# A change to a kernel

A Trainium2 kernel in Tile. Each change is traced through the code before it is run; then its result is given, and at the end why.

## The inputs

The reference program's inputs, by name, type and shape:

~~~text
x: float32 [4, 96, 64, 64]
L0_conv_ln_g: float32 [2, 96]
L0_conv_ln_b: float32 [2, 96]
L0_conv_in_w: float32 [2, 96, 384]
L0_conv_conv_w: float32 [2, 192, 4]
L0_conv_conv_b: float32 [2, 192]
L0_conv_xproj_w: float32 [2, 192, 38]
L0_conv_dt_w: float32 [2, 6, 192]
L0_conv_dt_b: float32 [2, 192]
L0_conv_A_log: float32 [2, 192, 16]
L0_conv_Dp: float32 [2, 192]
L0_conv_out_w: float32 [2, 192, 96]
L0_conv_gp_w: float32 [96, 96]
L0_conv_gp_b: float32 [96]
L0_conv_fus_w: float32 [96, 192]
L0_conv_fus_b: float32 [96]
L0_conv_bn_g: float32 [96]
L0_conv_bn_b: float32 [96]
L1_conv_norm_w: float32 [96]
L1_conv_in_proj_w: float32 [643, 96]
L1_conv_conv_w: float32 [448, 4]
L1_conv_conv_b: float32 [448]
L1_conv_dt_bias: float32 [3]
L1_conv_A_log: float32 [3]
L1_conv_D: float32 [3]
L1_conv_gnorm_w: float32 [192]
L1_conv_out_proj_w: float32 [96, 192]
L2_conv_ln_g: float32 [2, 96]
L2_conv_ln_b: float32 [2, 96]
L2_conv_in_w: float32 [2, 96, 384]
L2_conv_conv_w: float32 [2, 192, 4]
L2_conv_conv_b: float32 [2, 192]
L2_conv_xproj_w: float32 [2, 192, 38]
L2_conv_dt_w: float32 [2, 6, 192]
L2_conv_dt_b: float32 [2, 192]
L2_conv_A_log: float32 [2, 192, 16]
L2_conv_Dp: float32 [2, 192]
L2_conv_out_w: float32 [2, 192, 96]
L2_conv_gp_w: float32 [96, 96]
L2_conv_gp_b: float32 [96]
L2_conv_fus_w: float32 [96, 192]
L2_conv_fus_b: float32 [96]
L2_conv_bn_g: float32 [96]
L2_conv_bn_b: float32 [96]
L3_conv_conv_w: float32 [96, 1, 7, 7]
L3_conv_conv_b: float32 [96]
L3_conv_ln_g: float32 [96]
L3_conv_ln_b: float32 [96]
L3_conv_w1: float32 [96, 384]
L3_conv_b1: float32 [384]
L3_conv_w2: float32 [384, 96]
L3_conv_b2: float32 [96]
L3_conv_layer_scale: float32 [96, 1, 1]
~~~

## The kernel

This version passes the check below. Parts that the changes do not touch are left out, as marked.

~~~python
from contextlib import ExitStack
import numpy as np
import concourse.bass as bass
import concourse.tile as tile
from concourse import mybir
from concourse.bass import ds
from concourse.masks import make_identity
from concourse._compat import with_exitstack
F32 = mybir.dt.float32
AF = mybir.ActivationFunctionType
ALU = mybir.AluOpType
AX = mybir.AxisListType
PSUM = bass.MemoryType.PSUM
DRAM = bass.MemoryType.DRAM
B, C, HH, WW = 4, 96, 64, 64
L = HH * WW
P = 128
T = 512
# ... lines 19 to 24 left out
QUART = 32
HALFP = P // 2
HALVES = (slice(0, HALFP), slice(HALFP, P))
HEIGHT = P // NST
NQU = QUART // HEIGHT
GS = 2
STEP = 2 * T
NS = L // STEP
D0 = (0, 128, 64)
DI = 192
# ... lines 35 to 38 left out
Q = 128
# ... lines 40 to 45 left out
PE_ROWS = 4
HID = 4 * C
class Consts:
    def __init__(self, tc, pool):
# ... lines 50 to 53 left out
        make_identity(nc, self.ident)
        self.center = pool.tile([C, C], F32, name="center")
        nc.vector.tensor_scalar(self.center, self.ident[:C, :C], -1.0 / C, None, ALU.add)
        self.mean = pool.tile([C, C], F32, name="mean")
        nc.vector.memset(self.mean, 1.0 / C)
        self.eps = pool.tile([P, 1], F32, name="eps")
        nc.vector.memset(self.eps, EPS)
IN_ORDER = mybir.DependencyInfo(mybir.DependencyClass.NoSync, mybir.DependencyReason.DATA)
class Tables:
    def __init__(self, tc):
        self.tc, self.scalar = tc, tc.nc.scalar
        self.loaded = self.scalar.preload_act_table_set(EXP_LN)
        self.last = self.loaded
    def _behind(self, ins, first):
        order = mybir.DependencyInfo(mybir.DependencyClass.NoSync, mybir.DependencyReason.DATA)
        self.tc.add_manual_dep(ins.ins, first.ins.name, order, reason="table set")
    def exp_ln(self, out, in_, func, **kw):
        self.last = self.scalar.activation(out, in_, func, **kw)
        self._behind(self.last, self.loaded)
    def other(self, out, in_, func, back=True, **kw):
        ins = self.scalar.activation(out, in_, func, **kw)
        self._behind(ins, self.loaded)
        self._behind(ins, self.last)
        self.last = ins
        if not back:
            self.loaded = ins
            return
        self.loaded = self.scalar.preload_act_table_set(EXP_LN)
        self._behind(self.loaded, ins)
def rsqrt(act, out, in_, eps):
    act.exp_ln(out, in_, AF.Ln, bias=eps)
    act.exp_ln(out, out, AF.Exp, scale=-0.5)
def layernorm(nc, k, pools, src, dst, g, b, tag="ln"):
    work, psum = pools
    pc = psum.tile([P, T], F32, tag=tag, name="pc")[:C]
    nc.tensor.matmul(pc, lhsT=k.center, rhs=src, start=True, stop=True)
    sq = work.tile([C, T], F32, name="sq")
    nc.scalar.activation(sq, pc, AF.Square)
    pv = psum.tile([P, T], F32, tag=tag, name="pv")[:C]
    nc.tensor.matmul(pv, lhsT=k.mean, rhs=sq, start=True, stop=True)
    rs = work.tile([C, T], F32, name="rs")
# ... lines 95 to 107 stand in the diff
    if c == 0:
        nc.vector.memset(h[:C, 0:3], 0.0)
    else:
        nc.scalar.copy(h[:C, 0:3], h[:C, STEP : STEP + 3])
    def bank(name):
        return psum.tile([P, T], F32, tag="mm", name=name)
    centered, roots = [], []
    for n in range(2):
# ... lines 116 to 122 stand in the diff
        centered.append((pc, sq))
        yield
# ... lines 125 to 131 stand in the diff
    into = [h[:C, ds(3 + n * T, T)] for n in range(2)]
    for n in range(2):
        nc.vector.tensor_tensor(into[n], centered[n][0], roots[n], ALU.mult)
    yield
    for n in range(2):
        nc.scalar.activation(
            into[n], into[n], AF.Identity, bias=wt["ln"][:, 1:2], scale=wt["ln"][:, 0:1]
        )
    yield
    x = made["x"] = work.tile([P, 3, T], F32, name="x", bufs=2)
    for j in range(3):
        pu = bank("pu")
        for tap in range(4):
            kk = C + 1 if tap == 3 else C
            for i in range(2):
                nc.tensor.matmul(
                    pu[HALFP * i : HALFP * (i + 1)],
                    lhsT=wt["conv"][:kk, tap, D0[j] : D0[j] + HALFP],
                    rhs=h[:kk, ds(i * T + tap, T)], start=(tap == 0), stop=(tap == 3),
                )
            if tap == 3:
                nc.scalar.copy(x[:, j], pu)
                if j == 2:
                    k.act.other(x, x, AF.Silu)
            yield
    z = made["z"] = work.tile([P, 3, T], F32, name="z", bufs=2)
    def gate(j):
        pz = bank("pz")
        for i in range(2):
            nc.tensor.matmul(
                pz[HALFP * i : HALFP * (i + 1)],
                lhsT=wt["in"][:, DIN + D0[j] : DIN + D0[j] + HALFP],
                rhs=h[:C, ds(3 + i * T, T)], start=True, stop=True,
            )
        nc.scalar.copy(z[:, j], pz)
    gate(0)
    yield
    dbl = work.tile([P, T], F32, name="dbl")
    pd = bank("pd")
    for j in range(3):
        for i in range(2):
            half = ds(HALFP * i, HALFP)
            nc.tensor.matmul(
                pd[half], lhsT=wt["xproj"][half, j], rhs=x[half, j], start=(j == 0), stop=(j == 2),
            )
        if j == 2:
            nc.scalar.activation(dbl, pd, AF.Identity, bias=wt["one"])
        yield
    rows = dram.tile([P, T], F32, name="rows")
    nc.sync.dma_start(rows, dbl)
    gate(1)
# ... lines 183 to 243 stand in the diff
    store(2)
# ... lines 245 to 265 stand in the diff
        self.fuse, self.spread_out, self.reload = fuse
        self.work, self.state, self.psum = pools
        nc = tc.nc
# ... lines 269 to 275 stand in the diff
                self.tc.nc.sync.dma_start(g[name][:, i], src)
    def b_or_c(self, g, which):
        return g["made"]["bc"][:, which]
    def spread(self, g):
        nc = self.tc.nc
        g["bs"] = self.psum.tile([P, GS, T], F32, tag="bs", name="bs", bufs=2)
        if g["dma"]:
            self.exps(g, g["bs"])
            g["terms"] = g["bs"], g["du"]
            return
        for i in range(GS):
            rows = ds(HALFP * i, HALFP)
            nc.tensor.matmul(
                g["bs"][:, i], lhsT=self.sel["du"][rows, g["half"], g["q"]],
                rhs=g["made"]["du"][rows, g["j"]], start=True, stop=True,
            )
        g["terms"] = g["da"], g["bs"]
    def product(self, g):
        if g["dma"]:
            self.tc.nc.gpsimd.tensor_tensor(g["du"], g["du"], self.b_or_c(g, 0), ALU.mult)
    def exps(self, g, out):
        n = g["n"]
        self.k.act.exp_ln(out, g["da"], AF.Exp, scale=g["wt"]["a"][:, g["j"], n : n + 1])
    def decay(self, g):
        if not g["dma"]:
            self.exps(g, g["da"])
    def scan(self, g):
        nc = self.tc.nc
        c, j = g["c"], g["j"]
        da, dbx = g["terms"]
        if not g["dma"]:
            nc.vector.tensor_tensor(dbx, dbx, self.b_or_c(g, 0), ALU.mult)
        hs = self.state.tile([P, GS, T], F32, name="hs", bufs=4)
        n = g["n"]
        init = 0.0 if c == 0 else self.carry[:, j, n : n + 1]
        out, da, dbx = (x.rearrange("p i t -> p (i t)") for x in (hs, da, dbx))
        nc.vector.tensor_tensor_scan(out, da, dbx, init, ALU.mult, ALU.add)
        g["hs"] = hs
    def after(self, g):
        nc, hs = self.tc.nc, g["hs"]
        g["hc"] = self.state.tile([P, GS, T], F32, name="hc", bufs=5)
        nc.gpsimd.tensor_tensor(g["hc"], hs, self.b_or_c(g, 1), ALU.mult)
# ... lines 318 to 320 left out
    def sums(self, g, other):
        nc = self.tc.nc
        q, j, made = g["q"], g["j"], g["made"]
        if q == 0:
            made["py"] = self.psum.tile([P, T], F32, tag="py", name="py", bufs=1)
        py = made["py"]
        for x in (other, g):
            for i in range(GS):
                nc.tensor.matmul(
                    py[ds(HALFP * i + QUART * x["half"], QUART)], lhsT=self.sel["sum"][:, q],
                    rhs=x["hc"][:, i], start=(q == 0), stop=(q == NQU - 1),
                )
    def skip(self, g):
        made, j = g["made"], g["j"]
        self.tc.nc.tensor.matmul(
            made["py"], lhsT=g["wt"]["d"][:, j], rhs=made["x"][:, j], start=False, stop=False
        )
    def close(self, g):
        j, made = g["j"], g["made"]
        if j == 0:
            made["y"] = self.work.tile([P, 3, T], F32, name="y", bufs=2)
        self.tc.nc.vector.tensor_tensor(made["y"][:, j], made["py"], made["z"][:, j], ALU.mult)
    def project(self, g, i, *parts):
        nc = self.tc.nc
        half = ds(HALFP * i, HALFP)
        for j in parts:
            if j is None:
                self.po = self.psum.tile([P, T], F32, tag="po", name="po", bufs=1)[:C]
                lhsT, rhs = g["wt"]["of_x"], self.tokens(g, i)
            else:
                lhsT, rhs = g["wt"]["out"][half, j], g["made"]["y"][half, j]
            nc.tensor.matmul(self.po, lhsT=lhsT, rhs=rhs, start=(j is None), stop=(j == 2))
    def keep(self, g, i):
        xs = self.tokens(g, i)
        if g["sub"] == 0:
            self.tc.nc.scalar.copy(xs, self.po)
        else:
            self.fuse(g, i, xs, self.po)
    def run(self, steps, wts, front, first, later):
        units = [(j, q, p) for j in range(3) for q in range(NQU) for p in range(2)]
        made = [first] + [{} for _ in steps[1:]]
# ... lines 362 to 368 stand in the diff
        total, each = len(groups), len(units)
        fronts = []
        traced = self.tc.nc.cur_bb.bb.instructions
        last = {}
        for n in range(-LEAD, total + 26):
            start = len(traced)
            if (n + LEAD) % each == 0 and (step := (n + LEAD) // each + 1) < len(steps):
                fronts.append((n, front(step, made[step])))
            def at(lag):
                return groups[n - lag] if 0 <= n - lag < total else None
            for stage, lag in (
                (self.load, -5), (self.spread, -1), (self.decay, -2), (self.after, 1),
                (self.product, -2),
            ):
                if g := at(lag):
                    stage(g)
            if g := at(0):
                self.scan(g)
            if (g := at(4)) and g["last"]:
                self.close(g)
            def completed(*stages):
                for lag, what, i, subs, *rest in stages:
                    if (g := at(lag)) and g["last"] and g["j"] == 2 and g["sub"] in subs:
                        what(g, i, *rest)
            completed(
                (22, self.keep, 1, (0, 1)), (23, self.spread_out, 1, (1,)), (24, self.reload, 1, (1,)),
                (15, self.keep, 0, (0, 1)), (16, self.spread_out, 0, (1,)),
            )
            for began, parts in fronts:
                for _ in range(PACE.get(n - began, 0)):
                    next(parts, None)
            if later and n >= later[0][0]:
                if next(later[0][1], True):
                    later.pop(0)
            for lag, j in SKIP:
                if (g := at(lag)) and g["last"] and g["j"] == j:
                    self.skip(g)
            if (g := at(3)) and g["half"]:
                self.sums(g, at(4))
            completed(
# ... lines 409 to 412 left out
            for ins in traced[start:]:
                if ins.engine not in self.engines:
                    continue
                if ins.engine in last:
                    self.tc.add_manual_dep(ins, last[ins.engine].name, IN_ORDER, reason="order")
                last[ins.engine] = ins
def mamba_weights(nc, act, ident, wpool, w, sub, wt):
    def load(name, shape):
        wt[name] = wpool.tile(shape, F32, name=f"w_{name}{sub}")
# ... lines 422 to 428 left out
    nc.vector.tensor_tensor(
        conv[:C], conv[:C], wt["in"][:, None, :DIN].to_broadcast([C, 4, DIN]), ALU.mult
# ... lines 431 to 434 left out
    for half in HALVES:
        nc.sync.dma_start(xp[half, :, :nb], w["xproj"][sub, :HALFP, :, :nb])
        nc.sync.dma_start(xp[half, :, QUART : QUART + NST], w["xproj"][sub, :HALFP, :, nb:])
    wt["dt"] = wpool.tile([P, DIN], F32, name=f"w_dt{sub}")
    nc.vector.memset(wt["dt"], 0.0)
    for b in range(2):
        nc.sync.dma_start(wt["dt"][HALFP * b : HALFP * b + RANK + 1], w["dt"][sub])
    yield
    d = wpool.tile([P, 3, 1], F32, name=f"w_d{sub}")
    for half in HALVES:
        nc.sync.dma_start(d[half, :, 0], w["d"][sub, :HALFP])
    yield
    wt["d"] = wpool.tile([P, 3, P], F32, name=f"w_dd{sub}")
    nc.vector.tensor_tensor(
        wt["d"], ident[:, None].to_broadcast([P, 3, P]), d.to_broadcast([P, 3, P]), ALU.mult
    )
    wt["a"] = wpool.tile([P, 3, HALFP // HEIGHT], F32, name=f"w_a{sub}")
    for s in range(NST):
        nc.sync.dma_start(
            wt["a"][s * HEIGHT : (s + 1) * HEIGHT],
            w["a"][sub, :HALFP, :, s].rearrange("(n d) j -> d j n", d=HEIGHT),
# ... lines 456 to 459 left out
    for half in HALVES:
        nc.sync.dma_start(wt["out"][half], w["out"][sub, :HALFP])
    yield
    act.exp_ln(wt["a"], wt["a"], AF.Exp)
# ... lines 464 to 466 left out
def mamba_fusion(ctx: ExitStack, tc, k, src, dst, w):
    nc = tc.nc
    one = ctx.enter_context(tc.tile_pool(name="m1", bufs=1))
    chunks = []
    def fetch(parts=1):
# ... lines 472 to 474 left out
        chunks.append(one.tile([C, STEP], F32, name="X", bufs=5))
        for i in range(parts):
            t = ds(i * STEP // parts, STEP // parts)
            nc.sync.dma_start(
                chunks[n][:, t], src[n // NS, :, ds(n % NS * STEP + i * STEP // parts, STEP // parts)]
            )
    fetch(2)
    work = ctx.enter_context(tc.tile_pool(name="mwork", bufs=1))
    state = ctx.enter_context(tc.tile_pool(name="mstate", bufs=3))
    psum = ctx.enter_context(tc.tile_pool(name="mps", bufs=2, space=PSUM))
    dram = ctx.enter_context(tc.tile_pool(name="mdram", bufs=3, space=DRAM))
    one7 = one.tile([P, 1], F32, name="one7")
    nc.gpsimd.memset(one7, 0.0)
    for q in range(0, P // QUART, 2):
        nc.gpsimd.affine_select(
            out=one7, in_=one7, compare_op=ALU.not_equal, fill=1.0, base=-(QUART * q + RANK),
            pattern=[[0, 1]], channel_multiplier=1,
        )
    h = one.tile([C + 1, STEP + 3], F32, name="h")
    nc.vector.memset(h[C : C + 1], 1.0)
    sel = {
        "du": one.tile([P, 2, NQU, P], F32, name="seldu"),
        "sum": one.tile([P, NQU, QUART], F32, name="selsum"),
    }
    nc.gpsimd.memset(sel["du"], 0.0)
    for b in range(2):
        nc.gpsimd.affine_select(
            out=sel["du"], in_=sel["du"], compare_op=ALU.not_equal, fill=1.0, base=-HALFP * b,
            pattern=[[-QUART, 2], [-HEIGHT, NQU], [0, NST], [-1, HEIGHT]], channel_multiplier=1,
        )
    for q in range(NQU):
        pq = psum.tile([P, T], F32, tag="mm", name="pq")[:, :QUART]
        nc.tensor.transpose(pq, sel["du"][:QUART, 0, q], k.ident[:QUART, :QUART])
        nc.vector.tensor_copy(sel["sum"][:, q], pq)
    sums, means, squares = (one.tile([C, B * NT], F32, name=n) for n in ("sums", "means", "sqs"))
    def fuse(g, i, xs, po):
        n = g["b"] * NT + 2 * g["c"] + i
        b = g["b"]
        nc.scalar.activation(
            xs, po, AF.Identity, bias=gb[:, b : b + 1], accum_out=sums[:, n : n + 1]
        )
    def tokens(g, i):
        return chunks[g["b"] * NS + g["c"]][:, ds(i * T, T)]
    def spread_out(g, i):
# ... lines 519 to 525 stand in the diff
        nc.sync.dma_start(dst[g["b"], :, ds(g["c"] * STEP + i * T, T)], xs)
    def reload(g, i):
        fetch()
    fus = one.tile([C, 2, C], F32, name="fus")
    vec = one.tile([C, 4], F32, name="vec")
    wts = [{"one": one7, "of_x": k.ident[:C, :C]}, {"one": one7}]
    for _ in mamba_weights(nc, k.act, k.ident, one, w, 0, wts[0]):
        pass
    carry = one.tile([P, 3, HALFP // HEIGHT], F32, name="carry")
    steps = [(b, sub, c) for b in range(B) for sub in range(2) for c in range(NS)]
    parts = one.tile([C, B, NT], F32, name="parts")
    def front(n, made):
        b, sub, c = steps[n]
        pooled = None if sub else parts[:, b]
        return mamba_front(
            tc, k, chunks[b * NS + c], (work, psum, dram), wts[sub], pooled, c, h, made
        )
    for _ in range(4):
        fetch()
    gsum = one.tile([C, B], F32, name="gsum")
    gp = one.tile([C, B], F32, name="gp")
    gb = one.tile([C, B], F32, name="gb")
    gpw = one.tile([C, C], F32, name="gpw")
    made = {}
    for _ in front(0, made):
        pass
    def other_weights():
        yield from mamba_weights(nc, k.act, k.ident, one, w, 1, wts[1])
        nc.sync.dma_start(gpw, w["gp_wT"])
        nc.sync.dma_start(fus, w["fus_wT"].rearrange("(q c) o -> c q o", q=2))
        nc.sync.dma_start(vec, w["vecs"])
        yield
    def folded():
        wts[1]["of_x"] = fus[:, 0]
# ... lines 560 to 566 stand in the diff
            nc.scalar.copy(wts[1]["out"][:, j], pw)
            yield
    def pooled_rows(b):
        at = slice(b, b + 1)
        nc.vector.reduce_sum(gsum[:, at], parts[:, b], axis=AX.X)
        yield
        pg = psum.tile([P, T], F32, tag="po", name="pg", bufs=1)[:C, :1]
        nc.tensor.matmul(pg, lhsT=gpw, rhs=gsum[:, at], start=True, stop=True)
        nc.scalar.activation(gp[:, at], pg, AF.Relu, bias=vec[:, 0:1], scale=1.0 / L)
        yield
        pg = psum.tile([P, T], F32, tag="po", name="pg", bufs=1)[:C, :1]
        nc.tensor.matmul(pg, lhsT=fus[:, 1], rhs=gp[:, at], start=True, stop=True)
        nc.scalar.activation(gb[:, at], pg, AF.Identity, bias=vec[:, 1:2])
    each = 3 * HALFP // HEIGHT
    later = [(each, other_weights()), (2 * each - 2, folded())] + [
        ((2 * b * NS + NS) * each - 2, pooled_rows(b)) for b in range(B)
    ]
    Scan(tc, k, tokens, (work, state, psum), sel, carry, (fuse, spread_out, reload)).run(
        steps, wts, front, made, later
    )
    norm = k.norms.pop()
    n = 1.0 / (B * NT)
    mv = one.tile([C, 3], F32, name="mv")
    mean, var, between = (mv[:, i : i + 1] for i in range(3))
    nc.vector.reduce_sum(mean, sums, axis=AX.X)
    nc.vector.tensor_scalar_mul(mean, mean, n / T)
    nc.vector.tensor_scalar_add(means, means, mean)
    nc.vector.tensor_tensor(means, means, means, ALU.mult)
    nc.vector.reduce_sum(between, means, axis=AX.X)
    nc.vector.reduce_sum(var, squares, axis=AX.X)
    nc.vector.scalar_tensor_tensor(var, between, float(T), var, ALU.mult, ALU.add)
    sc, sh = norm[:, 0:1], norm[:, 1:2]
    k.act.exp_ln(sc, var, AF.Ln, scale=n / T, bias=k.eps[:C])
    k.act.exp_ln(sc, sc, AF.Exp, scale=-0.5)
    nc.vector.tensor_tensor(sc, sc, vec[:, 2:3], ALU.mult)
    nc.vector.tensor_tensor(sh, mean, sc, ALU.mult)
    nc.vector.tensor_tensor(sh, vec[:, 3:4], sh, ALU.subtract)
    return sc, sh
PIECES = (
    (0, 0, 96, 0, 0), (0, 96, 128, 1, 0), (1, 0, 64, 1, 32), (1, 64, 128, 2, 0), (2, 0, 32, 2, 64),
    (2, 32, 128, 3, 0),
# ... lines 608 to 610 left out
class Ssd:
    def __init__(self, ctx, tc, k, src, dst, w):
# ... lines 613 to 615 left out
        one = self.one = ctx.enter_context(tc.tile_pool(name="s1", bufs=1))
        self.work = ctx.enter_context(tc.tile_pool(name="swork", bufs=2))
# ... lines 618 to 632 left out
        nc.vector.tensor_scalar(
            self.mask[:, :, 0], self.tri, 1.0, 1e30, ALU.subtract, ALU.mult
# ... lines 635 to 647 left out
    def weights_of(self, w):
# ... lines 649 to 656 left out
        nc.vector.tensor_tensor(conv, conv, xs[:, None].to_broadcast([C, 4, DI]), ALU.mult)
# ... lines 658 to 673 left out
        k.act.exp_ln(self.a[:, 0], self.ad[:, 0], AF.Exp)
# ... lines 675 to 681 left out
        for j, rows, n, of in (
            (0, slice(0, P), slice(0, P), 0), (1, low, low, 1), (2, up, low, 0), (3, low, up, 0),
            (3, up, up, 2),
        ):
            nc.sync.dma_start(self.opw[rows, j], w["out"][n, of])
            nc.sync.dma_start(gn[rows, j : j + 1], w["gnorm"][n, of : of + 1])
        for j in range(4):
            nc.vector.tensor_scalar(
                self.opw[:, j], self.opw[:, j], gn[:, j : j + 1], 0.25, ALU.mult, ALU.mult
            )
    def bank(self, tag):
        bufs = {"front": 3, "out": 1}.get(tag, 2)
        return self.psum.tile([P, T], F32, tag=tag, name=tag, bufs=bufs)
    def begin(self):
        nc, k = self.nc, self.k
        rest = self.xn[1][:C]
        for c in range(NT):
            nc.sync.dma_start(self.X[:, ds(c * T, T)], self.raw[0, :, ds(c * T, T)])
            nc.sync.dma_start(rest[:, ds(PAD + c * T, T)], self.res[0, :, ds(c * T, T)])
            if c == 1:
                yield
        self.batch = 0
        rows = self.dram.tile([NH, L], F32, name="dtrows")
        sq, pd = {}, {}
        for n in range(NT + 4):
            if 0 <= (c := n - 4):
                row = self.work.tile([C, T], F32, tag="nsq", name="dtrow")[:NH]
                nc.scalar.copy(row, pd.pop(c))
                nc.scalar.dma_start(rows[:, ds(c * T, T)], row)
            if n < NT:
                x = self.X[:, ds(n * T, T)]
                nc.scalar.activation(x, x, AF.Identity, bias=self.bn[1], scale=self.bn[0])
                nc.vector.tensor_tensor(x, x, rest[:, ds(PAD + n * T, T)], ALU.add)
                sq[n] = self.work.tile([C, T], F32, tag=("nx", "nr")[n % 2], name="sq")
                nc.scalar.activation(sq[n], x, AF.Square)
            if 0 <= (c := n - 1) < NT:
                pv = self.bank("front")[:C]
                nc.tensor.matmul(pv, lhsT=k.mean, rhs=sq[c], start=True, stop=True)
                rsqrt(k.act, sq[c], pv, self.eps)
            if 0 <= (c := n - 2) < NT:
                xn = self.xn[0][:C, ds(PAD + c * T, T)]
                nc.vector.scalar_tensor_tensor(
                    xn, self.X[:, ds(c * T, T)], self.norm, sq.pop(c), ALU.mult, ALU.mult
                )
            if 0 <= (c := n - 3) < NT:
                pd[c] = self.step_rows(0, c)
        return rows
    def rmsnorm(self, b):
# ... lines 730 to 736 left out
        def affine(n, g):
            x = g["x"]
            nc.scalar.activation(x, x, AF.Identity, bias=self.bn[1], scale=self.bn[0])
        def residual(n, g):
            nc.vector.tensor_tensor(g["x"], g["x"], g["res"], ALU.add)
        def squared(n, g):
            g["sq"] = self.work.tile([C, T], F32, name="nsq")
            nc.scalar.activation(g["sq"], g["x"], AF.Square)
            nc.scalar.dma_start(self.src[b, :, ds(n * T, T)], g["x"])
        def mean(n, g):
            g["pv"] = self.bank("front")[:C]
            nc.tensor.matmul(g["pv"], lhsT=k.mean, rhs=g["sq"], start=True, stop=True)
        def root(n, g):
            rsqrt(k.act, g["sq"], g["pv"], self.eps)
        def scaled(n, g):
            xn = self.xn[0][:C, ds(PAD + n * T, T)]
            nc.vector.scalar_tensor_tensor(xn, g["x"], self.norm, g["sq"], ALU.mult, ALU.mult)
# ... lines 754 to 785 left out
    def step_rows(self, o, c):
        pd = self.bank("front")[:NH]
# ... lines 788 to 792 left out
    def step_sizes(self, rows):
        nc, k = self.nc, self.k
        n = NQ * NH
        x, ua, lg = (
            self.work.tile([n, Q], F32, tag=m, name=m, bufs=1) for m in ("dtx", "ua", "row")
# ... lines 798 to 801 left out
        nc.scalar.activation(ua, x, AF.Abs)
        lo = self.work.tile([C, T], F32, tag="nsq", name="lo")[:n, :Q]
        k.act.exp_ln(ua, ua, AF.Exp, scale=-1.0)
        k.act.exp_ln(lg, ua, AF.Ln, bias=1.0)
        nc.scalar.activation(lo, ua, AF.Identity, bias=1.0)
        yield
        nc.vector.tensor_scalar_max(x, x, 0.0)
        nc.vector.scalar_tensor_tensor(lo, lo, 1.0, ua, ALU.subtract, ALU.subtract, reverse1=True)
        yield
        nc.gpsimd.tensor_tensor(x, x, lg, ALU.add)
        nc.gpsimd.tensor_tensor(x, x, lo, ALU.add)
        yield
        yield
        pt = self.bank("front")[:, :n]
        nc.tensor.transpose(pt, x, k.ident[:n, :n])
        yield
        self.dt = self.work.tile([P, n], F32, name="dt")
        nc.vector.tensor_copy(self.dt, pt)
        yield
    def decays(self, r):
        nc, k, dt = self.nc, self.k, self.dt
        n = NQ * NH
        da, dac, dec, edac, wt, ndac, whole = (
            self.work.tile([P, n], F32, name=m)
            for m in ("da", "dac", "dec", "edac", "wt", "ndac", "whole")
        )
        coef = self.work.tile([P, NQ, 3, NH], F32, name="coef")
        nc.vector.tensor_tensor(
            da.rearrange("p (c h) -> p c h", h=NH), dt.rearrange("p (c h) -> p c h", h=NH),
            self.a.to_broadcast([P, NQ, NH]), ALU.mult,
        )
        yield
        ps = self.bank("front")
        nc.tensor.matmul(ps[:, :n], lhsT=self.tri[:, r], rhs=da, start=True, stop=True)
        nc.tensor.matmul(ps[:, n : 2 * n], lhsT=self.ones, rhs=da, start=True, stop=True)
# ... lines 837 to 840 left out
        k.act.exp_ln(dec, whole, AF.Exp)
        k.act.exp_ln(edac, dac, AF.Exp)
        nc.gpsimd.tensor_tensor(wt, whole, dac, ALU.subtract)
        pt = self.bank("front")[:n, :Q]
        nc.tensor.transpose(pt, dac, k.ident)
        yield
        row = self.work.tile([n, Q], F32, name="row", bufs=1)
        nc.vector.tensor_copy(row, pt)
        k.act.exp_ln(wt, wt, AF.Exp)
# ... lines 850 to 856 left out
        nc.vector.tensor_tensor(coef[:, :, 1], by_chunk[1], by_chunk[0], ALU.mult)
        nc.vector.tensor_copy(coef[:, :, 2], self.ad[:, 1:2].to_broadcast([P, NQ, NH]))
        return dict(ndac=ndac, dec=dec, edac=edac, coef=coef, rows=rows)
    def prelude(self, b, o, r):
        if r == 0:
            if (b, o) == (0, 0):
                rows = yield from self.begin()
                yield
            else:
                rows = yield from self.rmsnorm(b) if o == 0 else self.turn()
            self.ready.add((b, o))
            yield from self.step_sizes(rows)
        self.seq[b, o, r] = yield from self.decays(r)
# ... lines 870 to 877 left out
    def front(self, b, o, r, blk, made, following):
# ... lines 879 to 882 left out
        def at(age, what, *args):
            plan.setdefault(age, []).append((what, args))
        held = {}
# ... lines 886 to 889 left out
        def channels(c):
            p = held["x", c] = self.bank("front")[:, :DI]
# ... lines 892 to 896 left out
        def biased(c):
            nc.vector.tensor_tensor(made["x"][:, c], held.pop(("x", c)), self.xbias, ALU.add)
        def project(i):
            q, (t0, n) = i // 3, STRETCHES[i % 3]
            p = self.bank("front")
# ... lines 902 to 907 left out
        def begin(i):
            if i == 0:
                made["bc"] = self.work.tile([P, 2, BLK], F32, name="bc")
            q, t0, n, shifts = held["bc", i]
            out = made["bc"][:, q, ds(t0, n)]
            held["bc", i] = q, out, shifts
            nc.scalar.activation(
                out, shifts[3], AF.Identity, bias=self.bcbias[:, q : q + 1],
                scale=self.taps[:, q, 3:4],
            )
        def convolve(i):
            q, out, shifts = held.pop(("bc", i))
            for tap in range(3):
                nc.vector.scalar_tensor_tensor(
                    out, shifts[tap], self.taps[:, q, tap : tap + 1], out, ALU.mult, ALU.add
                )
        def gates(c):
            if c == 0:
                self.z[blk] = self.work.tile([P, QB, DI], F32, name="z", bufs=L // BLK + 1)
            p = held["z", c] = self.bank("front")[:, : 2 * DI]
# ... lines 928 to 936 left out
        def silu():
            k.act.other(made["x"], made["x"], AF.Silu, back=False)
            k.act.other(made["bc"], made["bc"], AF.Silu, back=(r == 1))
            if r == 0:
                z = self.z[blk]
                k.act.other(z, z, AF.Silu)
# ... lines 943 to 946 left out
        def turned(c):
            if c == 0:
                made["bt"] = self.work.tile([P, QB, DST], F32, name="bt")
            p = held["bt", c] = self.bank("front")
# ... lines 951 to 954 left out
        def kept(c):
# ... lines 956 to 962 left out
        for i in range(6):
            at(8 + 3 * i, project, i)
            at(9 + 3 * i, begin, i)
# ... lines 966 to 971 left out
        for c in (0, 4):
            at(33 + c // 2, turned, c)
            at(34 + c // 2, kept, c)
# ... lines 975 to 985 left out
    def mask_of(self, g):
        seg = g["seg"] = self.work.tile([P, NH, Q], F32, name="seg", bufs=6)
        self.nc.gpsimd.tensor_tensor(
            seg, g["pair"]["dr"][:, ds(g["c"] % 2 * NH, NH)],
            self.mask[:, g["r"]].to_broadcast([P, NH, Q]), ALU.add,
        )
    def decay(self, g):
        seg, n0 = g["seg"], (g["blk"] * QB + g["c"]) * NH
        ndac = self.seq_of(g)["ndac"]
        for h in range(NH):
            self.k.act.exp_ln(seg[:, h], seg[:, h], AF.Exp, bias=ndac[:, n0 + h : n0 + h + 1])
    def scores(self, g, halves):
        c, made = g["c"], g["made"]
# ... lines 999 to 1001 left out
    def weights(self, g):
        seg = g["seg"]
        self.nc.vector.tensor_tensor(
            seg, seg, g["cb"][:, None].to_broadcast([P, NH, Q]), ALU.mult
        )
    def inputs(self, g):
        c, made = g["c"], g["made"]
# ... lines 1009 to 1011 left out
        self.nc.gpsimd.tensor_tensor(
            xs, x.to_broadcast([P, 3, NH, HD]), coef.to_broadcast([P, 3, NH, HD]), ALU.mult
# ... lines 1014 to 1021 left out
    def state(self, g, halves):
        if g["last"]:
# ... lines 1024 to 1028 left out
    def decayed(self, g, before):
        if g["last"]:
            return
        g["prev"] = self.work.tile([P, DI], F32, name="prev", bufs=3)
        if not g["first"]:
            self.nc.gpsimd.tensor_tensor(
                self.heads(g["prev"]), self.heads(before["prev"]), self.by_head(g, "dec"), ALU.mult
            )
    def update(self, g):
        if g["last"]:
# ... lines 1039 to 1041 left out
        else:
            self.nc.vector.tensor_tensor(g["prev"], g["prev"], g["st"], ALU.add)
    def carried(self, g, before):
        g["py"] = self.bank("y")
# ... lines 1046 to 1056 left out
    def decayed_out(self, g):
        g["y"] = self.work.tile([P, DI], F32, name="y", bufs=3)
        if not g["first"]:
            self.nc.vector.tensor_tensor(
                self.heads(g["y"]), self.heads(g["py"][:, DI : 2 * DI]), self.by_head(g, "edac"),
                ALU.mult,
            )
    def skip(self, g):
        if not g["first"]:
            self.nc.gpsimd.tensor_tensor(g["y"], g["y"], g["xs"][:, 2], ALU.add)
    def gate(self, g):
        nc, pair, c = self.nc, g["pair"], g["c"]
        if "yz" not in pair:
            pair["yz"] = self.work.tile([P, 2, DI], F32, name="yz", bufs=3)
            pair["ssq"] = self.work.tile([P, 2], F32, name="ssq", bufs=3)
        py = g["py"][:, :DI]
        nc.vector.tensor_tensor(py, g["xs"][:, 2] if g["first"] else g["y"], py, ALU.add)
        nc.vector.tensor_tensor(pair["yz"][:, c % 2], py, g["made"]["z"][:, c], ALU.mult)
# ... lines 1075 to 1077 left out
    def scale(self, g):
        nc, k = self.nc, self.k
        yz, ssq = g["pair"]["yz"], g["pair"]["ssq"]
        k.act.exp_ln(ssq, ssq, AF.Ln, scale=1.0 / DI, bias=k.eps)
        k.act.exp_ln(ssq, ssq, AF.Exp, scale=-0.5)
        for n in range(2):
            nc.scalar.activation(yz[:, n], yz[:, n], AF.Copy, scale=ssq[:, n : n + 1])
    def by_channels(self, g):
        yz = g["pair"]["yz"]
        pt = g["pair"]["pt"] = self.bank("out")
        for n in range(3):
            tok = yz.rearrange("p i n -> p (i n)")[:, n * P : (n + 1) * P]
            self.nc.tensor.transpose(pt[:, n * Q : (n + 1) * Q], tok, self.k.ident)
    def turned(self, g):
        yt = g["pair"]["yt"] = self.work.tile([P, 3, Q], F32, name="yt")
        self.nc.vector.tensor_copy(yt.rearrange("p i n -> p (i n)"), g["pair"]["pt"][:, : 3 * Q])
    def project(self, g):
        yt = g["pair"]["yt"]
        po = g["pair"]["po"] = self.bank("out")[:C, : 2 * Q]
# ... lines 1097 to 1102 left out
    def finish(self, g):
# ... lines 1104 to 1107 left out
        X = self.X
# ... lines 1109 to 1113 left out
        self.nc.vector.tensor_tensor(x, x, po, ALU.add)
# ... lines 1115 to 1123 left out
    def run(self):
# ... lines 1125 to 1130 left out
        made = [{} for _ in steps]
        chunks = []
        for n, (b, o, r, blk) in enumerate(steps):
            for m in range(QB):
                pair = {} if m % 2 == 0 else pair
                chunks.append(dict(
                    b=b, o=o, r=r, blk=blk, c=m if r == 0 else QB - 1 - m, made=made[n], pair=pair,
                    first=(m == 0 and n % nblk == 0), last=(m == QB - 1 and n % nblk == nblk - 1),
# ... lines 1139 to 1166 left out
        last, fronts = {}, []
        for n in range(-6, len(chunks) + 7):
# ... lines 1169 to 1174 left out
            if n % QB == QB - 2 and (m := (n + 2) // QB + 1) < len(steps):
                fronts.append((4 * n, front(m)))
# ... lines 1177 to 1190 left out
            if (g := at(5)) and g["second"]:
                self.turned(g)
            if g := at(1):
                self.gate(g)
# ... lines 1195 to 1209 left out
            halves = self.bank("halves").rearrange("p (i n) -> p i n", i=2)
            if g := at(-1):
                self.state(g, halves)
# ... lines 1213 to 1216 left out
            if (g := at(2)) and g["second"]:
                self.scale(g)
# ... lines 1219 to 1233 left out
            for ins in traced[began:]:
                if ins.engine not in engines:
                    continue
                if ins.engine in last:
                    self.tc.add_manual_dep(ins, last[ins.engine].name, IN_ORDER, reason="order")
                last[ins.engine] = ins
# ... lines 1240 to 1244 left out
def convnext(ctx: ExitStack, tc, k, src, out, w):
    raw, before, (bn_scale, bn_shift), src = src
    nc = tc.nc
    one = ctx.enter_context(tc.tile_pool(name="c1", bufs=1))
    work = ctx.enter_context(tc.tile_pool(name="cwork", bufs=2))
# ... lines 1250 to 1257 left out
    def load(n):
        b, half = units[n]
        edges = (0, 8, 16, 24, 32, 35) if half == 0 else (29, 32, 40, 48, 56, 64)
        for y0, y1 in zip(edges, edges[1:]):
            size = (y1 - y0) * WW
            t = ds(y0 * WW, size)
            x, r = (work.tile([C, T], F32, name=m, bufs=3)[:, :size] for m in ("raw", "before"))
# ... lines 1265 to 1267 left out
            nc.scalar.activation(x, x, AF.Identity, bias=bn_shift, scale=bn_scale)
            row = y0 + HALF - high * half
            (nc.gpsimd if n else nc.vector).tensor_tensor(
                images[n % 4][:, row : row + y1 - y0, HALF : HALF + WW],
                x.rearrange("c (h w) -> c h w", w=WW), r.rearrange("c (h w) -> c h w", w=WW), ALU.add,
# ... lines 1273 to 1293 left out
    nc.vector.tensor_tensor(
        diag, quad.to_broadcast(diag.shape),
        taps.rearrange("p g y x -> p (g y x)")[:, :, None].to_broadcast(diag.shape), ALU.mult,
# ... lines 1297 to 1299 left out
    size = (high + PE_ROWS - 1) * wide + QUART
    below = (strip + KS - 1 - PE_ROWS) * wide
    def stack(i):
        n, g = items[i]
        band = bands[n % 4][QUART * g : QUART * (g + 1)]
        shifted = work.tile([P, size], F32, name="shifted", bufs=4)
        strips = work.tile([P, below], F32, name="strips", bufs=4)
        for s in range(4):
            nc.sync.dma_start(shifted[QUART * s : QUART * (s + 1)], band[:, ds(s, size)])
# ... lines 1309 to 1317 left out
    wt = {}
# ... lines 1319 to 1321 left out
        wt[name] = one.tile(shape, F32, name=f"c_{name}")
        nc.sync.dma_start(wt[name], w[name])
    ln_g, ln_b, b2, scale = (wt["vecs"][:, i : i + 1] for i in range(1, 5))
    shift = one.tile([C, 1], F32, name="shift")
    nc.vector.tensor_tensor(shift, b2, scale, ALU.mult)
# ... lines 1327 to 1331 left out
    nc.vector.tensor_tensor(wt["b1"], wt["b1"], pb, ALU.add)
    nc.vector.tensor_scalar_mul(wt["w1"], wt["w1"], ln_g)
    def first_taps(i):
# ... lines 1335 to 1337 left out
        for m in range(2 * PE_ROWS):
# ... lines 1339 to 1345 left out
            if m == 2 * PE_ROWS - 1:
                nc.scalar.activation(acc, p, AF.Identity, bias=conv_b[:, g : g + 1])
                accs.append(acc)
            yield
    def other_taps(i):
        n, g = items[i]
        acc = accs[i].rearrange("p (h w) -> p h w", w=WW)
        for tap in range(PE_ROWS * KS, KS * KS):
            y, x = tap // KS - PE_ROWS, tap % KS
            nc.vector.scalar_tensor_tensor(
                acc, stacks[i][1][:, y : y + strip, x : x + WW], kern[:, g, tap : tap + 1], acc,
                ALU.mult, ALU.add,
# ... lines 1358 to 1360 left out
        if g == 0:
            turned.append(work.tile([C, 4, T], F32, name="turned"))
        for s in range(4):
            nc.sync.dma_start(
                turned[n][QUART * g : QUART * (g + 1), s], accs[i][QUART * s : QUART * (s + 1)]
            )
    def bank(tag, bufs):
        return psum.tile([P, T], F32, tag=tag, name=tag, bufs=bufs)
    def center(n, s):
        pc = bank("ln", 2)[:C]
        nc.tensor.matmul(pc, lhsT=k.center, rhs=turned[n][:, s], start=True, stop=True)
        sq = work.tile([C, T], F32, name="sq")
        nc.scalar.activation(sq, pc, AF.Square)
        return pc, sq
    def variance(sq):
        pv = bank("ln", 2)[:C]
        nc.tensor.matmul(pv, lhsT=k.mean, rhs=sq, start=True, stop=True)
        rs = work.tile([C, T], F32, name="rs")
        rsqrt(k.act, rs, pv, k.eps[:C])
        return rs
    def normed(pc, rs):
        hn = work.tile([C, T], F32, name="hn")
        nc.vector.tensor_tensor(hn, pc, rs, ALU.mult)
        return hn
    def mlp(n):
        b, half = units[n]
        stored = []
        pc, sq = center(n, 0)
        yield
        rs = variance(sq)
        yield
        hn = normed(pc, rs)
        pc, sq = center(n, 1)
        yield
        rs = variance(sq)
        for s in range(4):
            for last, at in stored:
                nc.sync.dma_start(out[b, :, at], last)
            t, x = ds((4 * half + s) * T, T), hn
            g = work.tile([P, HID // P, T], F32, name="g")
            for j in range(HID // P):
                p = bank("hid", 3)
# ... lines 1403 to 1405 left out
                k.act.other(
                    g[:, j], p, AF.Gelu, bias=wt["b1"][:, j : j + 1], back=(j == HID // P - 1)
                )
                if j == 0 and s < 3:
                    hn = normed(pc, rs)
                if j == 2 and s < 2:
                    pc, sq = center(n, s + 2)
                yield
            po = bank("out", 1)[:C]
            for j in range(HID // P):
# ... lines 1416 to 1418 left out
                if j == 0 and s < 2:
                    rs = variance(sq)
                if j == HID // P - 1:
                    y = work.tile([C, T], F32, name="y", bufs=3)
                    nc.scalar.activation(y, po, AF.Identity, bias=shift, scale=scale)
                    rows = y.rearrange("c (h w) -> c h w", w=WW)
                    at = HALF + s * strip
                    nc.gpsimd.tensor_tensor(
                        rows, rows, images[n % 4][:, at : at + strip, HALF : HALF + WW], ALU.add
# ... lines 1428 to 1430 left out
        for last, at in stored:
            nc.sync.dma_start(out[b, :, at], last)
    accs, turned = [], []
# ... lines 1434 to 1436 left out
    rest = iter(())
    for i, (n, g) in enumerate(items):
        if g == 0:
            following = load(n + 2) if n + 2 < len(units) else iter(())
        if i + groups < len(items):
            stacks.append(stack(i + groups))
        ahead = first_taps(i + 2) if i + 2 < len(items) else iter(())
        here = other_taps(i)
        for m in range(2 * PE_ROWS):
            next(ahead, None)
            next(here, None)
            if m == 2 and g == 0:
                for _ in rest:
                    pass
                rest = mlp(n - 1) if n else iter(())
            next(rest, None)
# ... lines 1453 to 1457 left out
        next(rest, None)
    for last in (rest, mlp(len(units) - 1)):
        for _ in last:
# ... lines 1461 to 1473 left out
def _pack(x):
# ... lines 1475 to 1498 left out
    last = np.concatenate([np.zeros(DI, g["conv_b"].dtype), g["conv_b"], g["dt_bias"]])
    def halves(a):
        gap = np.zeros_like(a[128:])
        rest = [np.concatenate([a[128:], gap]), np.concatenate([gap, a[128:]])]
        return np.stack([a[:128]] + rest, axis=1)
    out.update(
        L1_in=np.concatenate([g["in_proj_w"].T, last[None]]),
# ... lines 1506 to 1522 left out
def kernel(**inputs):
    import concourse.bacc as bacc
    from concourse.bass_utils import run_bass_kernel_spmd
# ... lines 1526 to 1536 left out
~~~

## The check

Each version is built for the chip and then run in the instruction-level simulator with its race detector on. The run must end, and the outputs must be finite and agree with the reference within bounds. A version can fail by a data race, a semaphore race, a deadlock, NaN or inf, wrong values, a read of memory that it has not written, or a refusal by the build. The simulator fills memory that was never written with NaN and refuses most reads of bytes that still belong to an earlier tile. Tile gives a tile its slot at its first write; tiles of one tag take their slots in the order in which the code first writes them, while other ready work may be reordered; a deadlock over slots is found when the kernel is built.

## Change 1, to the kernel above

~~~diff
--- before.py
+++ after.py
@@ -95,13 +95,6 @@
     rsqrt(k.act, rs, pv, k.eps[:C])
     nc.vector.tensor_tensor(dst, pc, rs, ALU.mult)
     nc.gpsimd.tensor_scalar(dst, dst, g, b, ALU.mult, ALU.add)
-def softplus_tail(nc, act, relu, u, t, w):
-    act.exp_ln(u, u, AF.Exp, scale=-1.0)
-    act.exp_ln(t, u, AF.Ln, bias=1.0)
-    nc.scalar.activation(w, u, AF.Identity, bias=1.0)
-    nc.vector.scalar_tensor_tensor(w, w, 1.0, u, ALU.subtract, ALU.subtract, reverse1=True)
-    nc.gpsimd.tensor_tensor(relu, relu, t, ALU.add)
-    nc.gpsimd.tensor_tensor(relu, relu, w, ALU.add)
 def mamba_front(tc, k, x_in, pools, wt, parts, c, h, made):
     nc = tc.nc
     work, psum, dram = pools
@@ -116,7 +109,7 @@
         xs = x_in[:, ds(n * T, T)]
         pc = bank("pc")[:C]
         nc.tensor.matmul(pc, lhsT=k.center, rhs=xs, start=True, stop=True)
-        sq = work.tile([P, T], F32, tag="ua", name="sq", bufs=4)[:C]
+        sq = work.tile([P, T], F32, tag="ua", name="sq", bufs=3)[:C]
         if parts is not None:
             nc.scalar.activation(sq, xs, AF.Copy, accum_out=parts[:, 2 * c + n : 2 * c + n + 1])
         nc.scalar.activation(sq, pc, AF.Square)
@@ -125,7 +118,7 @@
     for n in range(2):
         pv = psum.tile([P, T], F32, tag="po", name="pv", bufs=1)[:C]
         nc.tensor.matmul(pv, lhsT=k.mean, rhs=centered[n][1], start=True, stop=True)
-        rs = work.tile([P, T], F32, tag="lg", name="rs", bufs=3)[:C]
+        rs = work.tile([P, T], F32, name="rs", bufs=2)[:C]
         rsqrt(k.act, rs, pv, k.eps[:C])
         roots.append(rs)
         yield
@@ -183,61 +176,42 @@
     yield
     bc = made["bc"] = work.tile([P, 2, 2, T], F32, name="bc", bufs=2)
     du = made["du"] = work.tile([P, 3, T], F32, name="du", bufs=2)
-    kept = []
-    def begin(j):
-        pt = bank("pt")
-        for i in range(2):
-            half = ds(HALFP * i, HALFP)
-            nc.tensor.matmul(
-                pt[half], lhsT=wt["dt"][half, D0[j] : D0[j] + HALFP], rhs=dbl[half], start=True,
-                stop=True,
-            )
-        kept.append(softplus(nc, k.act, work, pt))
-    def rest(j):
-        delta, t, u, v, x = kept[j]
-        nc.vector.scalar_tensor_tensor(delta, x, 0.0, t, ALU.max, ALU.add)
-    def lost(j):
-        u, v = kept[j][2:4]
-        nc.gpsimd.tensor_tensor(v, u, v, ALU.subtract)
-    def size(j):
-        delta, v = kept[j][0], kept[j][3]
-        nc.gpsimd.tensor_tensor(delta, delta, v, ALU.add)
+    def sizes():
+        deltas = []
+        for j in range(3):
+            pt = bank("pt")
+            for i in range(2):
+                half = ds(HALFP * i, HALFP)
+                nc.tensor.matmul(
+                    pt[half], lhsT=wt["dt"][half, D0[j] : D0[j] + HALFP], rhs=dbl[half], start=True,
+                    stop=True,
+                )
+            delta = work.tile([P, T], F32, name="delta", bufs=3)
+            k.act.other(delta, pt, AF.Softplus, back=(j == 2))
+            deltas.append(delta)
+            yield
+        return deltas
     def sized(j):
-        nc.gpsimd.tensor_tensor(du[:, j], kept[j][0], made["x"][:, j], ALU.mult)
+        nc.gpsimd.tensor_tensor(du[:, j], deltas[j], x[:, j], ALU.mult)
     def store(j):
-        for name, value in (("dd", kept[j][0]), ("dg", du[:, j])):
+        for name, value in (("dd", deltas[j]), ("dg", du[:, j])):
             made[name, j] = dram.tile([P, T], F32, name=f"{name}{j}")
             nc.sync.dma_start(made[name, j], value)
-    begin(0)
-    yield
-    begin(1)
-    yield
-    rest(0)
-    lost(0)
+    deltas = yield from sizes()
     for i in range(2):
         for q in range(2):
             r = HALFP * i + (QUART if q else RANK + 1)
             nc.sync.dma_start(
                 bc[:, q, i], rows[r : r + NST, None].to_broadcast([NST, HEIGHT, T])
             )
-    yield
-    size(0)
-    rest(1)
-    begin(2)
-    yield
     sized(0)
-    lost(1)
-    rest(2)
-    gate(2)
     yield
     store(0)
-    size(1)
     yield
     sized(1)
-    lost(2)
     yield
     store(1)
-    size(2)
+    gate(2)
     yield
     sized(2)
     yield
@@ -245,21 +219,11 @@
     yield
     k.act.other(z, z, AF.Silu)
 PACE = {
-    0: 2, 1: 1, 2: 1, 3: 1, 4: 1, 6: 1, 7: 2, 8: 2, 9: 1, 10: 1, 11: 2, 12: 2, 13: 1, 15: 1, 16: 2,
-    17: 1, 18: 1, 19: 1, 20: 1, 21: 1, 22: 1, 23: 1, 24: 1, 25: 1, 26: 1, 27: 1, 28: 1, 29: 1,
+    0: 2, 1: 1, 2: 1, 3: 1, 4: 1, 6: 1, 7: 1, 8: 2, 9: 1, 10: 1, 11: 1, 12: 2, 13: 1, 14: 1, 15: 1,
+    16: 1, 17: 2, 18: 1, 19: 1, 20: 1, 21: 1, 22: 1, 23: 2, 24:1, 25: 1, 26: 1, 27: 1, 28: 1, 29: 1,
 }
 LEAD = 8
 SKIP = ((-1, 0), (0, 1), (-2, 2))
-def softplus(nc, act, work, x):
-    u = work.tile([P, T], F32, tag="ua", name="ua", bufs=4)
-    t = work.tile([P, T], F32, tag="lg", name="lg", bufs=3)
-    nc.scalar.activation(u, x, AF.Abs)
-    act.exp_ln(u, u, AF.Exp, scale=-1.0)
-    act.exp_ln(t, u, AF.Ln, bias=1.0)
-    v = work.tile([P, T], F32, name="v", bufs=2)
-    nc.scalar.activation(v, u, AF.Identity, bias=1.0)
-    nc.scalar.activation(v, v, AF.Identity, bias=-1.0)
-    return work.tile([P, T], F32, name="delta", bufs=3), t, u, v, x
 class Scan:
     def __init__(self, tc, k, tokens, pools, sel, carry, fuse):
         self.tc, self.k, self.tokens, self.sel, self.carry = tc, k, tokens, sel, carry
@@ -269,7 +233,7 @@
         self.engines = [e.engine for e in (nc.tensor, nc.vector, nc.scalar, nc.gpsimd, nc.sync)]
     def load(self, g):
         for name, which in (("da", "dd"), ("du", "dg")) if g["dma"] else (("da", "dd"),):
-            g[name] = self.state.tile([P, GS, T], F32, tag="da", name=name, bufs=8)
+            g[name] = self.state.tile([P, GS, T], F32, tag="da", name=name, bufs=9)
             for i in range(GS):
                 r = HALFP * i + HEIGHT * g["n"]
                 src = g["made"][which, g["j"]][r : r + HEIGHT].partition_broadcast(NST)
@@ -362,7 +326,7 @@
         groups = [
             dict(
                 b=b, sub=sub, c=c, wt=wts[sub], made=made[n], j=j, q=q, half=p, n=NQU * p + q,
-                last=(q == NQU - 1 and p == 1), dma=(q % 2 == 0 and p == 1),
+                last=(q == NQU - 1 and p == 1), dma=(p == 1 and (q % 2 == 0 or (j, q) == (0, 3))),
             )
             for n, (b, sub, c) in enumerate(steps) for j, q, p in units
         ]
@@ -519,7 +483,7 @@
         n = g["b"] * NT + 2 * g["c"] + i
         xs = tokens(g, i)
         nc.scalar.mul(means[:, n : n + 1], sums[:, n : n + 1], -1.0 / T)
-        sq = work.tile([P, T], F32, tag="ua", name="sqs", bufs=4)[:C]
+        sq = work.tile([P, T], F32, tag="ua", name="sqs", bufs=3)[:C]
         nc.scalar.activation(
             sq, xs, AF.Square, bias=means[:, n : n + 1], accum_out=squares[:, n : n + 1]
         )
@@ -560,7 +524,7 @@
         for j in range(3):
             pt = psum.tile([P, T], F32, tag="po", name="pt", bufs=1)[:C, :P]
             nc.tensor.transpose(pt, wts[1]["out"][:, j], k.ident)
-            turned = work.tile([P, T], F32, tag="ua", name="turned", bufs=4)[:C, :P]
+            turned = work.tile([P, T], F32, tag="ua", name="turned", bufs=3)[:C, :P]
             nc.scalar.copy(turned, pt)
             pw = psum.tile([P, T], F32, tag="po", name="pw", bufs=1)[:, :C]
             nc.tensor.matmul(pw, lhsT=turned, rhs=fus[:, 0], start=True, stop=True)
~~~

### Trace

1. Hunks in order.
 - `softplus_tail` is removed.
 - `sq` in `mamba_front`: tag "ua" goes from 4 to 3 slots.
 - `rs` leaves tag "lg" (3) for its own tag with 2.
 - The delta block becomes `sizes()` with `AF.Softplus` from PSUM, `sized`/`store` use `deltas`, and `gate(2)` moves behind `store(1)`.
 - `PACE` is rewritten and `softplus` removed.
 - `load`: tag "da" goes from 8 to 9 slots.
 - `dma` also becomes true for (j, q, p) = (0, 3, 1).
 - `sqs` and `turned` follow "ua" to 3.

2. Removed names. Are `softplus_tail` or `softplus` still called? `begin`, the only printed caller of `softplus`, is removed, and `step_sizes` writes its own formula. No printed line calls `softplus_tail`; the left-out lines cannot be checked.

3. Tag "ua" with 3. `sq` of n=0 and n=1 are held until their `pv` matmuls. `sqs` is written by one activation, whose useful result is `accum_out`. `turned` is held until its `pw` matmul. Two long holders plus one transient fit three slots. `rs` with 2: two roots are live until the two `into` products, and the next front's pair comes after those. Both close.

4. `sizes()`. `deltas = yield from sizes()` binds the enclosing local that `sized` and `store` read. `x` is the local `x = made["x"]`. Each `pt` is written by two matmuls on disjoint halves and read once by ScalarE, which may read PSUM. `delta` has 3 slots for three tiles. The next front's deltas come long after `store(2)`. Names and operands close. Whether the build has a table holding `Softplus` is not shown: the Trainium skill's ScalarE page lists functions with an ellipsis. That stays a residual risk of a refusal.

5. Constants. `NST` is left out, but `HEIGHT = P // NST`, `NQU = QUART // HEIGHT`, and the rows `RANK + 1` to `RANK + 1 + NST` must lie below `QUART` = 32, so `NST` < 32. The new `(j, q) == (0, 3)` needs `NQU` of at least 4, so `NST` is at least 16. With a power of two, `NST` = 16, `HEIGHT` = 8, `NQU` = 4, `each` = 24.

6. Tag "da". Groups n to n+5 are loaded when group n is scanned, and dma groups take two tiles. For j=0 the dma indices are 1, 5, 7, then 9 for j=1. The window 5..10 holds 6 + 3 = 9 tiles, which equals 9 slots; `da` of a dma group is freed already after `exps`. One more slot costs 4 KiB; dropping "v" (2 × 2 KiB), one "ua" and one "lg" slot returns 8 KiB. Closes.

7. Parts of a front, counted by yields.
 - Centring 2, roots 4, products 5, affine 6.
 - Convolution 3 × 4, to 18.
 - `gate(0)` 19, `pd` 22, `gate(1)` 23.
 - `sizes` 26, `sized(0)` with the `bc` DMAs 27, `store(0)` 28, `sized(1)` 29.
 - `store(1)` with `gate(2)` 30, `sized(2)` 31, `store(2)` 32, the final Silu 33.

8. `PACE` summed: offset 4 gives 6; 8 gives 10; 12 gives 15; 16 gives 19; 17 gives 21; 22 gives 26; 23 gives 28; 24 gives 29; 25 gives 30; 29 gives 34. All 33 parts run. Is `made["dd", 0]` present at its first load? Group 0 of the next step loads at lag -5, offset 24 + 8 - 5 = 27, and `store(0)` ran at offset 23. The new dma group, index 7, loads at offset 34 and needs `dg` 0, also from offset 23. Closes.

9. Overlap of fronts. A front starts every 24 iterations but lasts to offset 29. The front of step 1 begins at n = -8. At n = 16 it is at offset 24 and the front of step 2 is appended at offset 0. `fronts` is walked oldest first.
 - n = 16: old part 29 (`sized(1)`, no PSUM), then new parts 1 and 2 (`pc` for n=0 and n=1, each from `bank`).
 - n = 17: old part 30 (`store(1)`, `gate(2)`), then new part 3 (first `pv`).
 - n = 18: old part 31; new part 4.
 - n = 19: old part 32; new part 5, the two `into` products.

10. Does the late `gate(2)` read a correct `h`? It reads `h[:C, ds(3 + i * T, T)]`, columns 3..1026. New part 1 writes only columns 0..2, and the products come at n = 19, behind it in the trace. The values are those of the right chunk, provided the products wait for `gate(2)`, which Tile's dependency tracking makes them do.

11. PSUM slots under `gate(2)`. `bank` is `psum.tile([P, T], F32, tag="mm", name=name)` and the pool has `bufs=2`. In trace order the tag's first writes near here are `pt` for j=2, `pc` 0, `pc` 1 (n = 16), then `pz` of `gate(2)` (n = 17). Both `pc` tiles stay live until `nc.vector.tensor_tensor(into[n], centered[n][0], roots[n], ALU.mult)` at n = 19. So `pz` is the third tile of a two-slot tag with both slots held, and its first matmul must wait for the `into[0]` product.

12. Can that product run first? `into[0]` is `h[:C, 3:515]`, exactly the bytes that `gate(2)`'s i=0 matmul reads as `rhs`. The product follows that matmul in the trace, so it must wait for the read. The matmul waits for the slot, the slot for the product, and the product for the matmul: a cycle.

13. A second cycle is independent of `h`. `roots[0]` needs the `pv` matmul of new part 3, traced after `gate(2)` at n = 17. `run` chains the instructions of each engine with `add_manual_dep(ins, last[ins.engine].name, IN_ORDER, ...)`, so on TensorE `pv` stands behind `pz`. The product needs `pv`, and `pz` needs the product. Could reordering help by writing `pz` before the `pc` tiles? First writes of one tag follow code order, and the same chain fixes TensorE.

14. The earlier placement, for comparison. Before the change `gate(2)` lay in part 28, and the old `PACE` reached 28 at offset 23, n = 15, before the new `pc` tiles. The last old PSUM part therefore ended before the overlap. The new order breaks that spacing: by offset 23 it has reached only `store(0)`. Front 0 runs alone and does not meet this; the first failure is at the front of step 2.

15. Weighing. The slot cycle on "mm" is closed by two independent routes and holds on every schedule, so the scheduler should find it while building. A refusal over `AF.Softplus` is only possible. Buffers, names and loads otherwise close. The forecast is a deadlock over the two "mm" banks at `gate(2)`.

Verdict before the run: it deadlocks (chance of passing: 4 in 100).

### Result

The version deadlocked.

~~~text
DeadlockException: Deadlock detected!
Tile pz_726 (needed by I-727, InstMatmult from kernel.py::154) is waiting for a slot of tag 'mm' of pool 'mps' (bufs=2); all of that tag's slots are held by pc_696, pc_701.
Tile da_802 (needed by I-803, InstDMACopy from kernel.py::240) is waiting for a slot of tag 'da' (without tag= or offset=, a tile's tag is its name) of pool 'mstate' (bufs=9); all of that tag's slots are held by da_633, da_656, da_679, da_710, da_735, da_758, da_778, du_682, du_781.
If the tiles on a line above must be live at the same time, raise bufs= for their tag or give some of them another tag.
  line 1497, in kernel: with tile.TileContext(nc) as tc:
~~~

## Trying a fix

Steps 11 to 13 found this fault: `pz_726` is `gate(2)`'s tile, and `pc_696` and `pc_701` hold both `mm` slots. The second message line follows from it: `da_802` waits because later `spread` matmuls are chained behind `pz` on TensorE, so scans never free the 9 slots.

~~~diff
--- before.py
+++ after.py
@@ -206,4 +206,5 @@
             )
     sized(0)
+    gate(2)
     yield
     store(0)
@@ -212,5 +213,4 @@
     yield
     store(1)
-    gate(2)
     yield
     sized(2)
~~~

`gate(2)` moves to part 27, which `PACE` reaches at offset 23, n = 15, before the next front's `pc` tiles at n = 16. The slots it needs are freed by Softplus reads already traced, and no `mm` tile is left in parts 28 to 33. The 9 `da` slots cover the load window. Remaining risks are the build's and simulator's handling of `AF.Softplus`, its accuracy, and orders set by left-out lines. Chance of passing: 82 in 100.

The patched version passed the check.

The run confirms that the build and the check accept the patched order, on no chip run. It also bears out that `da_802` was a consequence, since 9 slots now suffice. The patch cures the fault for the check: `gate(2)` is traced before the next `pc` tiles, with no added edge. It gives up only the place of `gate(2)`, its two matmuls and its copy, behind `store(1)`. `AF.Softplus`, `PACE` and the slot counts passed together; no run tested one alone.

## Why change 1 failed

The deciding rule comes from the check's text: tiles of one tag are first written in code order, so a late tile cannot pass earlier ones. Before the change the same two banks sufficed because `gate(2)` ran as part 28, at offset 23, while the next front's first tiles come at offset 24 of the old one.

On a chip. The build stops while the instructions are being ordered, so no program exists and nothing reaches a chip.

The trace in hindsight. The forecast was right, by the real cause. Steps 11 to 13 decided it.

One false number, step 9: "lasts to offset 29". Part 33, the closing Silu, runs at offset 28; offset 29 only asks an exhausted generator. The argument is unaffected.

Step 5 rests on the left-out `NST` and the guess "With a power of two"; step 2 partly rests on left-out lines. Step 14's "front of step 2" fits but is only likely, since the message names no step.

The patched version keeps `AF.Softplus`, which settles the doubt of steps 4 and 15 about a build refusal. It also keeps the "ua", `rs` and "da" slots of the change, so the closings of steps 3 and 6 stand.

To carry over. When a change delays a tile's first write in interleaved generators that share a tag, recount parts against the pacing table, and check whether tiles of that tag that are now first written before it hold every slot while their release depends on it.
